# A change to a kernel

A Trainium2 kernel in raw Bass. Each change is traced through the code before it is run; then its result is given, and at the end why.

## The inputs

The reference program's inputs, by name, type and shape:

~~~text
L0_attn_x: float32 [4, 512, 128]
L0_attn_Wq: float32 [128, 128]
L0_attn_Wk: float32 [128, 128]
L0_attn_Wv: float32 [128, 128]
L0_attn_Wg: float32 [128, 128]
L0_attn_Wgk1: float32 [128, 16]
L0_attn_Wgk2: float32 [16, 128]
L0_attn_bgk2: float32 [128]
L0_attn_gamma: float32 [128]
L0_attn_beta: float32 [128]
L0_attn_Wout: float32 [128, 128]
L0_ffn_w1_w: float32 [512, 128]
L0_ffn_w1_s: float32 [512]
L0_ffn_w2_w: float32 [512, 128]
L0_ffn_w2_s: float32 [512]
L0_ffn_h1_w: float32 [512, 512]
L0_ffn_h1_s: float32 [512]
L0_ffn_h2_w: float32 [512, 512]
L0_ffn_h2_s: float32 [512]
L0_ffn_w3_w: float32 [128, 512]
L0_ffn_w3_s: float32 [128]
~~~

## The kernel

This version passes the check below. Parts that the changes do not touch are left out, as marked.

~~~python
from contextlib import ExitStack
import concourse.bass as bass
from concourse import mybir
P = 128
F32 = mybir.dt.float32
F32R = mybir.dt.float32r
ALU = mybir.AluOpType
ACT = mybir.ActivationFunctionType
EPS = 1e-5
GATE_SCALE = 1.0 / 16.0
SILU_SET, GELU_SET = "silu_and_others", "gelu_and_others"
def gla_ffn_kernel(nc, x, Wq, Wk, Wv, Wg, Wgk1, Wgk2, bgk2, gamma, beta, Wout,
                   w1_w, w1_s, w2_w, w2_s, h1_w, h1_s, h2_w, h2_s, w3_w, w3_s, out):
    B, L, HID = x.shape
    RANK = Wgk1.shape[1]
    D_HID = w1_w.shape[0]
    HEADS = 16
    DH = HID // HEADS
    TILES = L // P
    OB = D_HID // P
    assert HID == P and L == 512 and DH == 8 and OB == 4
    with ExitStack() as ctx:
        def sb(name, shape, dt=F32):
            return ctx.enter_context(nc.sbuf_tensor(name, shape, dt))
        def sem(name):
            return ctx.enter_context(nc.semaphore(name))
        def arena(name, nbytes, *tensors):
            base = -(-nc.sbuf_base // 32) * 32
            slab = sb(name, [P, nbytes // 4])
            return [nc.alloc_sbuf_tensor_at(n, shape, dt, offset=base + off) for n, shape, dt, off in tensors]
        ROW = L * 4
        x_hi, x_lo, f1_hi, f1_lo, lo_abs = arena(
            "place_f1", 2 * B * ROW, ("x_hi", [P, B, L], F32R, 0), ("x_lo", [P, B, L], F32R, B * ROW),
            ("f1_hi", [P, OB, L], F32R, 0), ("f1_lo", [P, OB, L], F32R, OB * ROW),
            ("lo_abs", [P, 2 * D_HID], F32, 0))
        h_raw, f2_hi, f2_lo = arena(
            "place_f2", 2 * OB * ROW, ("h_raw", [P, 2, OB, D_HID], F32, 0),
            ("f2_hi", [P, OB, L], F32R, 0), ("f2_lo", [P, OB, L], F32R, OB * ROW))
# ... lines 39 to 60 stand in the diff
        h_lo = sb("h_lo", [P, 2, OB, D_HID], F32R)
        w3_hi = sb("w3_hi", [P, OB, HID], F32R)
        w3_lo = sb("w3_lo", [P, OB, HID], F32R)
        ident = sb("ident", [P, P])
        center = sb("center", [P, P])
        rep = sb("rep", [P, DH, P], F32R)
        lo_sums = sb("lo_sums", [P, 6])
        lo_any = sb("lo_any", [P, 6])
        lo_flag = sb("lo_flag", [1, 1], mybir.dt.int32)
        ones = sb("ones", [P, 1])
# ... lines 71 to 76 left out
        z_a = sb("z_a", [P, 2, L])
        gate = sb("gate", [P, B, L])
# ... lines 79 to 90 left out
        x2 = sb("x2", [P, TILES, HID])
        x2_hi = sb("x2_hi", [P, L], F32R)
        x2_lo = sb("x2_lo", [P, L], F32R)
        SLOTS = 3
# ... lines 95 to 101 stand in the diff
        e_rstd = sb("e_rstd", [P, TILES])
        A = [ctx.enter_context(nc.psum_tensor(f"att{i}", [P, L], F32)) for i in range(4)]
        F = [ctx.enter_context(nc.psum_tensor(f"ffn{i}", [P, L], F32)) for i in range(4)]
        x_loaded = [sem(f"x_loaded{b}") for b in range(B)]
# ... lines 106 to 111 stand in the diff
        wout_loaded = sem("wout_loaded")
        w12_loaded = sem("w12_loaded")
        h1_loaded = sem("h1_loaded")
        h2_loaded = sem("h2_loaded")
        w3_loaded = sem("w3_loaded")
        consts_zero = sem("consts_zero")
        consts_ready = sem("consts_ready")
# ... lines 119 to 125 left out
        wT_hi_ready = sem("wT_hi_ready")
        wT_lo_ready = sem("wT_lo_ready")
        lo_summed = sem("lo_summed")
        lo_any_ready = sem("lo_any_ready")
# ... lines 130 to 133 left out
        beta_part_added = sem("beta_part_added")
        xT_ready = sem("xT_ready")
        x_hi_ready = sem("x_hi_ready")
        x_lo_ready = sem("x_lo_ready")
        kv_ready = sem("kv_ready")
        kv_copied = sem("kv_copied")
        z_ready = sem("z_ready")
        q_ready = sem("q_ready")
        g_ready = sem("g_ready")
        q_hi_ready = sem("q_hi_ready")
# ... lines 144 to 150 stand in the diff
        gate_ready = sem("gate_ready")
        u_ready = sem("u_ready")
        uT_ready = sem("uT_ready")
        q_rep_ready = sem("q_rep_ready")
        scanned = sem("scanned")
        y_ready = sem("y_ready")
# ... lines 157 to 200 left out
        def tile(j):
            return slice(j * P, (j + 1) * P)
        weight_banks = []
# ... lines 204 to 213 left out
        WB = len(weight_banks)
        lo_groups = [(w12_lo[:].rearrange("p n d -> p (n d)"), 2)]
# ... lines 216 to 229 left out
                return out_bank(layer, o)[:]
            return full[:, o % SLOTS]
        W3_BANK, Y_BANK = F[2], A[0]
        X_BANK = (A[0], F[0], F[1], F[2])
# ... lines 234 to 241 stand in the diff
        def _(sp):
            sp.dma_start(x_tok[:, 0], x_rows[0]).then_inc(x_loaded[0], 16)
            for n, w in enumerate((Wk, Wv)):
# ... lines 245 to 254 stand in the diff
            for n, w in enumerate((Wq, Wg)):
                sp.dma_start(proj_raw[:, 2 + n, :], w).then_inc(qg_w_loaded, 16)
            for b in range(2, B):
                sp.dma_start(x_tok[:, b], x_rows[b]).then_inc(x_loaded[b], 16)
            for n, w in enumerate((w1_w, w2_w)):
                sp.dma_start(w12_raw[:, n], w.rearrange("(o p) c -> p o c", p=P)).then_inc(w12_loaded, 16)
            sp.dma_start(wout[:], Wout).then_inc(wout_loaded, 16)
            sp.dma_start(h_raw[:, 0], h1_w.rearrange("(o p) c -> p o c", p=P)).then_inc(h1_loaded, 16)
            sp.dma_start(h_raw[:, 1], h2_w.rearrange("(o p) c -> p o c", p=P)).then_inc(h2_loaded, 16)
            sp.dma_start(w3_raw[:], w3_w).then_inc(w3_loaded, 16)
            def store_out(b):
                sp.wait_ge(out_ready, TILES * (b + 1) + 1)
                sp.dma_start(out_rows[b], out_tok[:, b]).then_inc(out_stored, 16)
# ... lines 268 to 271 left out
        def _(pool):
            nc.gpsimd.memset(ident[:], 0.0).then_inc(consts_zero, 1)
            nc.gpsimd.memset(rep_f[:], 0.0).then_inc(consts_zero, 1)
            nc.gpsimd.memset(center[:], -1.0 / P).then_inc(consts_zero, 1)
            pool.wait_ge(consts_zero, 1)
            nc.gpsimd.affine_select(out=ident[:], in_=ident[:], compare_op=ALU.not_equal, fill=1.0, base=0,
                                    pattern=[[-1, P]], channel_multiplier=1).then_inc(consts_ready, 1)
            pool.wait_ge(consts_zero, 2)
            rep_v = rep_f[:].rearrange("p k (h v) -> p k h v", v=DH)
            nc.gpsimd.affine_select(out=rep_v, in_=rep_v, compare_op=ALU.not_equal, fill=1.0, base=0,
                                    pattern=[[-1, DH], [-DH, HEADS], [0, DH]],
                                    channel_multiplier=1).then_inc(consts_ready, 1)
# ... lines 284 to 293 stand in the diff
                        if not (isinstance(b, int) and b == 0):
                            pool.wait_ge(uT_ready, DH * b)
                    pool.wait_ge(kv_copied, 2 * b + j // 2 + 1)
                    k_b = kv_tok[:, b, j, 0:HID].rearrange("p (h k) -> p k h", k=DH)
                    v_b = kv_tok[:, b, j, HID:2 * HID].rearrange("p (h v) -> p h v", v=DH)
                    nc.gpsimd.tensor_tensor(
# ... lines 300 to 309 stand in the diff
                    if k == 1:
                        if not (isinstance(b, int) and b == 0):
                            pool.wait_ge(oT_ready, b)
                        first = y[:, 0]
                    else:
                        pool.wait_ge(summed, (DH - 1) * b + k - 1)
                        first = o_acc[:]
                    nc.gpsimd.tensor_tensor(o_acc[:], first, y[:, k % 4], ALU.add).then_inc(summed, 1)
# ... lines 318 to 330 left out
            def rest(b, layer, o):
                pool.wait_ge(f1_hi_ready, OB * b + o + 1)
                pool.wait_ge(f1_ready, OB * b + o + 1)
                hi, lo = hidden[layer]
                nc.gpsimd.tensor_tensor(lo[:, o], full_block(layer, o), hi[:, o].bitcast(F32),
                                        ALU.subtract).then_inc(pool_rested, 1)
            def first_layer(b, f, follows):
                rest(b, 0, 0)
                rest(b, 0, 1)
                rest(b, 0, 2)
                if follows:
                    sum_over_k(b + 1, (1,))
                if f is not None:
                    e_rstd_of(f)
                if follows:
                    sum_over_k(b + 1, (2,))
            def step(a, f, follows):
# ... lines 348 to 352 left out
                    outer_products(a + 1, (1, 2))
                r_rstd_of(a)
                if follows:
# ... lines 356 to 369 stand in the diff
            r_rstd_of(0)
            outer_products(1, (3,))
            first_layer(0, None, True)
            with pool.Fori(0, B - 2) as i:
                step(i + 1, i, True)
            step(B - 1, B - 2, False)
            e_rstd_of(B - 1)
        @block.tensor
        def _(pe):
            def three_passes(ps, wh, wl, mh, ml, start=True, stop=True, before_lo=None):
                nc.tensor.matmul(ps, wh, mh, start=start, stop=False)
                nc.tensor.matmul(ps, wl, mh, start=False, stop=False)
                if before_lo is not None:
                    pe.wait_ge(*before_lo)
                return nc.tensor.matmul(ps, wh, ml, start=False, stop=stop)
            def transpose_x(b):
                pe.wait_ge(x_loaded[b], 16)
                for j in range(TILES):
                    last = nc.tensor.transpose(X_BANK[b][:, tile(j)], x_tok[:, b, j, :], ident[:])
                last.then_inc(xT_ready, 1)
            def project_kv(b):
                if b == 0:
                    pe.wait_ge(x_hi_ready, 1)
                    pe.wait_ge(x_lo_ready, 1)
                    pe.wait_ge(proj_lo_ready, 1)
                kv_h = proj_hi[:, 0:2, :].rearrange("p n c -> p (n c)")
# ... lines 396 to 402 stand in the diff
                        t = tile(2 * pair + half)
                        ps = KV_BANKS[b][pair][:, half * 2 * HID:(half + 1) * 2 * HID]
                        nc.tensor.matmul(ps, x_hi[:, b, t], kv_h, start=True, stop=False)
                        nc.tensor.matmul(ps, x_hi[:, b, t], kv_l, start=False, stop=False)
                        last = nc.tensor.matmul(ps, x_lo[:, b, t], kv_h, start=False, stop=True)
                    last.then_inc(kv_ready, 1)
            def project(b, n, bank, ready):
                three_passes(bank[:], proj_hi[:, n], proj_lo[:, n], x_hi[:, b], x_lo[:, b]).then_inc(ready, 1)
# ... lines 411 to 426 stand in the diff
                    if isinstance(b, int) and b == 0:
                        pe.wait_ge(q_lo_ready, 1)
                    else:
                        pe.wait_ge(x2_ready, TILES * b)
                        pe.wait_ge(e_sum_ready, b)
                elif k == 1:
                    if isinstance(b, int) and b == 0:
                        pe.wait_ge(kv_copied, 1)
                    else:
                        pe.wait_ge(x2_lo_ready, b)
                else:
                    pe.wait_ge(y_ready, DH * b + k - 1)
                nc.tensor.matmul(A[k % 2][:], rep[:, k], q_hi[:, b], start=True, stop=False)
                nc.tensor.matmul(A[k % 2][:], rep[:, k], q_lo[:, b], start=False, stop=True).then_inc(q_rep_ready, 1)
            def transpose_u(b, k):
                if k == 0:
                    pe.wait_ge(u_ready, TILES * (b + 1))
                    if not (isinstance(b, int) and b == 0):
# ... lines 445 to 451 stand in the diff
                    pe.wait_ge(scanned, DH * b + k - 1)
                for j in range(TILES):
                    last = nc.tensor.transpose(A[2 + k % 2][:, tile(j)], u_tok[:, j, k], ident[:])
                last.then_inc(uT_ready, 1)
            def transpose_o(b):
                pe.wait_ge(summed, (DH - 1) * (b + 1))
                for j in range(TILES):
                    last = nc.tensor.transpose(A[2][:, tile(j)], o_acc[:, tile(j)], ident[:])
                last.then_inc(oT_ready, 1)
            def center_o(b):
                nc.tensor.matmul(A[3][:], center[:], o_acc[:], start=True, stop=True).then_inc(centered, 1)
            def project_beta(b):
                pe.wait_ge(silu_g_ready, b + 1)
                pe.wait_ge(wout_beta_ready, 1)
                for j in range(TILES):
                    last = nc.tensor.matmul(G_BANK[b][:, tile(j)], silu_g[:, b, tile(j)], wout_beta[:], start=True, stop=True)
# ... lines 468 to 477 stand in the diff
                last.then_inc(x2T_ready, 1)
            def bank_read(b, layer, o):
                if layer == 0:
                    pe.wait_ge(f1_ready, OB * b + o + 1)
                else:
                    pe.wait_ge(gelu_ready, 2 * OB * b + OB * (layer - 1) + o + 1)
                if (layer, o) not in ON_POOL:
                    pe.wait_ge(*rested(b, layer, o))
            def ffn_in(b, o, with_lo):
                if o == 0:
                    pe.wait_ge(x2_hi_ready, b + 1)
                if o == 1:
                    pe.wait_ge(yT_ready, b + 1)
                if o >= 2:
                    pe.wait_ge(silu_a_ready, OB * b + o - 1)
                for n, ready in ((0, a_ready), (1, b_ready)):
                    bank = F[(2 * o + n) % 4]
                    if n == 1 and o >= 2:
                        bank_read(b, 0, o - 2)
                    nc.tensor.matmul(bank[:], w12_hi[:, n, tile(o)], x2_hi[:], start=True, stop=False)
                    if with_lo:
                        nc.tensor.matmul(bank[:], w12_lo[:, n, tile(o)], x2_hi[:], start=False, stop=False)
                    if o == 0 and n == 0:
                        pe.wait_ge(x2_lo_ready, b + 1)
                    nc.tensor.matmul(bank[:], w12_hi[:, n, tile(o)], x2_lo[:], start=False,
                                     stop=True).then_inc(ready, 1)
            def ffn_hidden(b, layer, o, with_lo):
                src_hi = hidden[layer - 1][0]
                bank = out_bank(layer, o)
# ... lines 507 to 522 left out
            def ffn_hidden_rest(b, layer, o):
                for c in range(OB):
                    pe.wait_ge(*rested(b, layer - 1, c))
                    last = nc.tensor.matmul(out_bank(layer, o)[:], h_hi[:, layer - 1, c, tile(o)],
                                            hidden[layer - 1][1][:, c], start=False, stop=(c == OB - 1))
                last.then_inc(hid_ready, 1)
            def ffn_out(b, with_lo):
# ... lines 530 to 535 left out
                for c in range(OB):
                    pe.wait_ge(*rested(b, 2, c))
                    last = nc.tensor.matmul(W3_BANK[:], w3_hi[:, c], f1_lo[:, c], start=False, stop=(c == OB - 1))
                last.then_inc(w3_ready, 1)
            def transpose_y(b):
                pe.wait_ge(yT_ready, b + 2)
                for j in range(TILES):
                    last = nc.tensor.transpose(Y_BANK[:, tile(j)], yT[:, tile(j)], ident[:])
                last.then_inc(y_tok_ready, 1)
# ... lines 545 to 562 stand in the diff
                ffn_in(b, 0, with_lo)
                ffn_in(b, 1, with_lo)
                if f is not None:
                    transpose_y(f)
                ffn_in(b, 2, with_lo)
                ffn_in(b, 3, with_lo)
                if follows:
                    replicate_q(b + 1, 0)
                    replicate_q(b + 1, 1)
                    transpose_u(b + 1, 2)
                    replicate_q(b + 1, 2)
                    transpose_u(b + 1, 3)
# ... lines 575 to 609 left out
            def rows(with_lo):
                with pe.Fori(0, B - 2) as i:
                    step(i + 1, i, with_lo, True)
                step(B - 1, B - 2, with_lo, False)
                for layer in (1, 2):
                    for o in range(OB):
                        ffn_hidden(B - 1, layer, o, with_lo)
                        ffn_hidden_rest(B - 1, layer, o)
                ffn_out(B - 1, with_lo)
# ... lines 619 to 630 stand in the diff
            transpose_x(1)
            transpose_u(0, 0)
            transpose_u(0, 1)
# ... lines 634 to 648 stand in the diff
                elif k == 5:
                    project_kv(1)
                elif k == 6:
                    project_q(1)
            project_kv(2)
            project_q(2)
# ... lines 655 to 687 stand in the diff
                rows(False)
        @block.scalar
        def _(act):
            def round_x(b):
                act.wait_ge(xT_ready, b + 1)
                nc.scalar.copy(x_hi[:, b], X_BANK[b][:]).then_inc(x_hi_ready, 1)
            def copy_kv(b):
                for pair in range(2):
                    act.wait_ge(kv_ready, 2 * b + pair + 1)
                    nc.scalar.copy(kv_tok[:, b, 2 * pair:2 * pair + 2, :].rearrange("p j c -> p (j c)"),
                                   KV_BANKS[b][pair][:]).then_inc(kv_copied, 1)
            def round_q(b):
                act.wait_ge(q_ready, b + 1)
                nc.scalar.copy(q_hi[:, b], Q_BANK[b][:]).then_inc(q_hi_ready, 1)
            def log_part(b):
                act.wait_ge(z_ready, b + 1)
# ... lines 704 to 710 stand in the diff
                nc.scalar.activation(z, z, ACT.Ln, bias=1.0).then_inc(z_ln_ready, 1)
            def gates(b):
                act.wait_ge(z_log_ready, b + 1)
                nc.scalar.activation(gate[:, b], gate[:, b], ACT.Exp, scale=GATE_SCALE).then_inc(gate_ready, 1)
            def silu_of_g(b):
                act.wait_ge(g_ready, b + 1)
                nc.scalar.activation(silu_g[:, b], G_BANK[b][:], ACT.Silu).then_inc(silu_g_ready, 1)
            def fold_beta():
                act.wait_ge(wout_loaded, 16)
                nc.scalar.activation(wout_beta[:], wout[:], ACT.Identity, scale=beta_col).then_inc(wout_beta_ready, 1)
            def keep_x2(b):
                act.wait_ge(x2_ready, TILES * (b + 1))
                nc.scalar.copy(x_tok[:, b], x2[:]).then_inc(x2_kept, 1)
            def round_x2(b):
                act.wait_ge(x2T_ready, b + 1)
                if not (isinstance(b, int) and b == 0):
                    act.wait_ge(b_ready, OB * b)
                nc.scalar.copy(x2_hi[:], A[1][:]).then_inc(x2_hi_ready, 1)
# ... lines 729 to 736 left out
            def ffn_round(b, o):
                act.wait_ge(f1_ready, OB * b + o + 1)
                nc.scalar.copy(f1_hi[:, o], full_block(0, o)).then_inc(f1_hi_ready, 1)
            def ffn_gelu(b, layer, o):
# ... lines 741 to 744 left out
                bank = out_bank(layer, o)
# ... lines 746 to 753 left out
            def out_normalise(b):
                act.wait_ge(e_rstd_ready, b + 1)
                act.wait_ge(e_shift_ready, b + 1)
                for j in range(TILES):
                    nc.scalar.activation(out_tok[:, b, j], out_tok[:, b, j], ACT.Identity, scale=e_rstd[:, j:j + 1],
                                         bias=e_shift[:, j:j + 1]).then_inc(out_ready, 1)
            def sum_lo(n):
                if n == 0:
                    act.wait_ge(g_ready, 2)
                lo, banks = lo_groups[n]
                act.wait_ge(wT_lo_ready, banks)
                if n >= 1:
                    act.wait_ge(lo_summed, n)
                nc.scalar.activation(lo_abs[:, 0:lo.shape[1]], lo.bitcast(F32), ACT.Abs,
# ... lines 768 to 781 stand in the diff
            def step(a, f):
                for o in range(OB):
                    ffn_gelu(f, 1, o)
# ... lines 785 to 791 left out
                first_layer(a, f)
            nc.scalar.preload_act_table_set("natural_log_exp_and_others")
            round_x(0)
            act.wait_ge(kv_w_loaded, 32)
            nc.scalar.copy(proj_hi[:, 0:2], proj_raw[:, 0:2]).then_inc(proj_hi_ready, 1)
            act.wait_ge(gk1T_ready, 1)
# ... lines 798 to 804 stand in the diff
            nc.scalar.copy(vec_cols[:], F[3][:, 0:VECS]).then_inc(vecs_ready, 1)
            act.wait_ge(qg_w_loaded, 32)
            nc.scalar.copy(proj_hi[:, 2:4], proj_raw[:, 2:4]).then_inc(proj_hi_ready, 1)
            act.wait_ge(vecs_ready, 1)
# ... lines 809 to 824 left out
            copy_kv(2)
            round_q(2)
            silu_of_g(0)
# ... lines 828 to 845 stand in the diff
            sum_lo(3)
            weight_bank_hi(9)
            weight_bank_hi(10)
            sum_lo(4)
            sum_lo(5)
            act.wait_ge(lo_summed, len(lo_groups))
# ... lines 852 to 862 left out
        def _(dve):
            def rest_of_x(b):
                dve.wait_ge(x_hi_ready, b + 1)
                nc.vector.tensor_tensor(x_lo[:, b], X_BANK[b][:], x_hi[:, b].bitcast(F32),
                                        ALU.subtract).then_inc(x_lo_ready, 1)
            def outer_product(j):
                dve.wait_ge(kv_copied, j // 2 + 1)
                k_b = kv_tok[:, 0, j, 0:HID].rearrange("p (h k) -> p k h", k=DH)
                v_b = kv_tok[:, 0, j, HID:2 * HID].rearrange("p (h v) -> p h v", v=DH)
                nc.vector.tensor_tensor(
# ... lines 873 to 882 stand in the diff
                                        ALU.subtract).then_inc(q_lo_ready, 1)
            def scan(b, k):
                dve.wait_ge(uT_ready, DH * b + k + 1)
                if k == 0:
                    dve.wait_ge(gate_ready, b + 1)
                if k >= 2:
                    dve.wait_ge(y_ready, DH * b + k - 1)
                elif not (isinstance(b, int) and b == 0):
                    dve.wait_ge(y_ready, DH * b)
                nc.vector.tensor_tensor_scan(state[:, k % 2], gate[:, b], A[2 + k % 2][:], 0.0,
                                             ALU.mult, ALU.add).then_inc(scanned, 1)
            def read_out(b, k):
                dve.wait_ge(q_rep_ready, DH * b + k + 1)
                dve.wait_ge(scanned, DH * b + k + 1)
                if k >= 4:
                    dve.wait_ge(summed, (DH - 1) * b + max(k - 4, 1))
                elif not (isinstance(b, int) and b == 0):
                    dve.wait_ge(summed, (DH - 1) * b)
                nc.vector.tensor_tensor(y[:, k % 4], A[k % 2][:], state[:, k % 2], ALU.mult).then_inc(y_ready, 1)
# ... lines 902 to 918 left out
            def add_beta_part(b):
                dve.wait_ge(beta_part_ready, b + 1)
                row = x_tok[:, b].rearrange("p j c -> p (j c)")
                nc.vector.tensor_tensor(row, G_BANK[b][:], row, ALU.add).then_inc(beta_part_added, 1)
# ... lines 923 to 950 left out
            def ffn_product(b, o):
                bank = F[(2 * o + 1) % 4]
                dve.wait_ge(b_ready, OB * b + o + 1)
                dve.wait_ge(silu_a_ready, OB * b + o + 1)
                nc.vector.scalar_tensor_tensor(full_block(0, o), bank[:], scales[:, 1, o:o + 1], full[:, o % SLOTS],
                                               ALU.mult, ALU.mult).then_inc(f1_ready, 1)
            def rest(b, layer, o):
                if (layer, o) in ON_POOL:
                    return
                if layer == 0:
                    dve.wait_ge(f1_hi_ready, OB * b + o + 1)
                else:
                    dve.wait_ge(gelu_ready, 2 * OB * b + OB * (layer - 1) + o + 1)
                hi, lo = hidden[layer]
                nc.vector.tensor_tensor(lo[:, o], full_block(layer, o), hi[:, o].bitcast(F32),
                                        ALU.subtract).then_inc(dve_rested, 1)
            def add_x2(b):
                dve.wait_ge(y_tok_ready, b + 1)
                dve.wait_ge(x2_kept, b + 1)
                nc.vector.tensor_tensor(out_tok[:, b].rearrange("p j c -> p (j c)"), Y_BANK[:],
                                        x_tok[:, b].rearrange("p j c -> p (j c)"), ALU.add).then_inc(e_sum_ready, 1)
            def e_statistics(b):
                dve.wait_ge(e_sum_ready, b + 2)
                dve.sem_inc(stats_seen, 1)
                statistics(b, out_tok[:, b].rearrange("p j c -> p (j c)"), e_stats, e_stats_ready, e_mv, e_mv_ready,
                           e_var, e_var_ready)
                nc.vector.tensor_scalar(e_minus[:], e_mv[:, :, 0], -1.0, 1.0, ALU.mult,
# ... lines 978 to 990 stand in the diff
                if f is not None:
                    add_x2(f)
                ffn_product(b, 2)
                if follows:
                    read_out(b + 1, 0)
                ffn_product(b, 3)
                if follows:
                    scan(b + 1, 2)
                    read_out(b + 1, 1)
                if f is not None:
                    e_statistics(f)
                rest(b, 0, 3)
                if follows:
                    scan(b + 1, 3)
                    read_out(b + 1, 2)
            def step(a, f, follows):
# ... lines 1007 to 1032 left out
                first_layer(a, f, follows)
            rest_of_x(0)
            dve.wait_ge(proj_hi_ready, 1)
            nc.vector.tensor_tensor(proj_lo[:, 0:2], proj_raw[:, 0:2], proj_hi[:, 0:2].bitcast(F32),
                                    ALU.subtract).then_inc(proj_lo_ready, 1)
# ... lines 1038 to 1104 stand in the diff
            last_row = B - 1
            for layer in (1, 2):
                for o in range(OB):
                    rest(last_row, layer, o)
# ... lines 1109 to 1128 left out
~~~

## The check

Each version is built for the chip and then run in the instruction-level simulator with its race detector on. The run must end, and the outputs must be finite and agree with the reference within bounds. A version can fail by a data race, a semaphore race, a deadlock, NaN or inf, wrong values, a read of memory that it has not written, or a refusal by the build. The simulator fills memory that was never written with NaN and refuses most reads of bytes that still belong to an earlier tile.

## Change 1, to the kernel above

~~~diff
--- before.py
+++ after.py
@@ -39,22 +39,25 @@
         w12_raw, w3_raw, out_tok = arena(
             "place_out", B * ROW, ("w12_raw", [P, 2, OB, HID], F32, 0), ("w3_raw", [P, D_HID], F32, 2 * ROW),
             ("out_tok", [P, B, TILES, HID], F32, 0))
-        rep_f, y = arena(
-            "place_y", 4 * ROW, ("rep_f", [P, DH, P], F32, 0), ("y", [P, 4, L], F32, 0))
+        rep_f, ones_f, y = arena(
+            "place_y", 4 * ROW, ("rep_f", [P, DH, P], F32, 0), ("ones_f", [1, L], F32, 3 * ROW), ("y", [P, 4, L], F32, 0))
         x_tok = sb("x_tok", [P, B, TILES, HID])
         proj_raw = sb("proj_raw", [P, 4, HID])
         proj_hi = sb("proj_hi", [P, 5, HID], F32R)
         proj_lo = sb("proj_lo", [P, 5, HID], F32R)
         wgk1 = sb("wgk1", [P, RANK])
         wgk1T = sb("wgk1T", [RANK, HID])
+        bias_row = sb("bias_row", [1, HID])
+        bias_hi = sb("bias_hi", [1, HID], F32R)
+        bias_lo = sb("bias_lo", [1, HID], F32R)
         wgk2 = sb("wgk2", [RANK, HID])
         wout = sb("wout", [P, HID])
         wout_beta = sb("wout_beta", [P, HID])
-        VECS = 4 * OB + 4
+        VECS = 4 * OB + 3
         vec_rows = sb("vec_rows", [VECS, P])
         vec_cols = sb("vec_cols", [P, VECS])
         scales = vec_cols[:, 0:4 * OB].rearrange("p (n o) -> p n o", o=OB)
-        w3_col, bgk2_col, gamma_col, beta_col = (vec_cols[:, 4 * OB + n:4 * OB + n + 1] for n in range(4))
+        w3_col, gamma_col, beta_col = (vec_cols[:, 4 * OB + n:4 * OB + n + 1] for n in range(3))
         w12_hi = sb("w12_hi", [P, 2, D_HID], F32R)
         w12_lo = sb("w12_lo", [P, 2, D_HID], F32R)
         h_hi = sb("h_hi", [P, 2, OB, D_HID], F32R)
@@ -95,7 +98,7 @@
         full = sb("full", [P, SLOTS, L])
         e_minus = sb("e_minus", [P, TILES])
         e_shift = sb("e_shift", [P, TILES])
-        yT = sb("yT", [P, L])
+        ones_row, yT = arena("place_yT", ROW, ("ones_row", [1, L], F32R, 0), ("yT", [P, L], F32, 0))
         e_stats = sb("e_stats", [P, TILES, 6])
         e_mv = sb("e_mv", [P, TILES, 2])
         e_var = sb("e_var", [P, TILES])
@@ -106,6 +109,8 @@
         kv_w_loaded = sem("kv_w_loaded")
         qg_w_loaded = sem("qg_w_loaded")
         gk_loaded = sem("gk_loaded")
+        bias_hi_ready = sem("bias_hi_ready")
+        bias_lo_ready = sem("bias_lo_ready")
         vecs_loaded = sem("vecs_loaded")
         vecs_turned = sem("vecs_turned")
         vecs_ready = sem("vecs_ready")
@@ -144,7 +149,6 @@
         q_lo_ready = sem("q_lo_ready")
         silu_g_ready = sem("silu_g_ready")
         z_abs_ready = sem("z_abs_ready")
-        z_min_ready = sem("z_min_ready")
         z_exp_ready = sem("z_exp_ready")
         z_ln_ready = sem("z_ln_ready")
         z_log_ready = sem("z_log_ready")
@@ -234,8 +238,8 @@
         Z_BANK = (A[3], F[3], F[0], F[1])
         KV_BANKS = ((A[1], A[2]), (F[3], F[2]), (F[3], F[2]), (F[3], F[2]))
         Q_BANK = (A[0], F[0], F[0], F[0])
-        G_BANK = (F[1],) * B
-        W_BANK = (F[2], F[3], F[0])
+        G_BANK = (F[1], F[2], F[3], F[0])
+        W_BANK = (A[0],) + (A[1],) * 4 + (F[1], F[2], F[3], F[0], F[1], F[2])
         U_ON_DVE = (2, 3)
         block = ctx.enter_context(nc.Block())
         @block.sync
@@ -245,10 +249,11 @@
                 sp.dma_start(proj_raw[:, n, :], w).then_inc(kv_w_loaded, 16)
             sp.dma_start(wgk1[:], Wgk1).then_inc(gk_loaded, 16)
             sp.dma_start(wgk2[:], Wgk2).then_inc(gk_loaded, 16)
+            sp.dma_start(bias_row[:], bgk2.rearrange("(o p) -> o p", p=P)).then_inc(gk_loaded, 16)
             for n, v in enumerate((w1_s, w2_s, h1_s, h2_s)):
                 sp.dma_start(vec_rows[n * OB:(n + 1) * OB, :],
                              v.rearrange("(o p) -> o p", p=P)).then_inc(vecs_loaded, 16)
-            for n, v in enumerate((w3_s, bgk2, gamma, beta)):
+            for n, v in enumerate((w3_s, gamma, beta)):
                 sp.dma_start(vec_rows[4 * OB + n:4 * OB + n + 1, :],
                              v.rearrange("(o p) -> o p", p=P)).then_inc(vecs_loaded, 16)
             sp.dma_start(x_tok[:, 1], x_rows[1]).then_inc(x_loaded[1], 16)
@@ -284,10 +289,11 @@
             nc.gpsimd.memset(half_neg[:], -0.5).then_inc(consts_ready, 1)
             nc.gpsimd.memset(eps[:], EPS).then_inc(consts_ready, 1)
             nc.gpsimd.memset(ones[:], 1.0).then_inc(consts_ready, 1)
+            nc.gpsimd.memset(ones_f[:], 1.0).then_inc(consts_ready, 1)
             pool.wait_ge(consts_zero, 3)
             nc.gpsimd.affine_select(out=center[:], in_=center[:], compare_op=ALU.not_equal, fill=1.0 - 1.0 / P, base=0,
                                     pattern=[[-1, P]], channel_multiplier=1).then_inc(consts_ready, 1)
-            pool.wait_ge(consts_ready, 6)
+            pool.wait_ge(consts_ready, 7)
             def outer_products(b, tiles):
                 for j in tiles:
                     if j == 0:
@@ -300,10 +306,6 @@
                         u_tok[:, j].rearrange("p k (h v) -> p k h v", v=DH),
                         v_b.unsqueeze(1).to_broadcast([P, DH, HEADS, DH]),
                         k_b.unsqueeze(3).to_broadcast([P, DH, HEADS, DH]), ALU.mult).then_inc(u_ready, 1)
-            def log_gate(b):
-                pool.wait_ge(z_min_ready, b + 1)
-                pool.wait_ge(z_ln_ready, b + 1)
-                nc.gpsimd.tensor_tensor(gate[:, b], gate[:, b], z_a[:, b % 2], ALU.subtract).then_inc(z_log_ready, 1)
             def sum_over_k(b, ks):
                 for k in ks:
                     pool.wait_ge(y_ready, DH * b + k + 1)
@@ -356,14 +358,7 @@
                     outer_products(a + 1, (3,))
                 first_layer(a, f, follows)
             outer_products(0, [j for j in range(TILES) if j not in U_ON_DVE])
-            log_gate(0)
-            log_gate(1)
-            sum_over_k(0, (1,))
-            sum_over_k(0, (2,))
-            log_gate(2)
-            sum_over_k(0, (3,))
-            log_gate(3)
-            sum_over_k(0, range(4, DH))
+            sum_over_k(0, range(1, DH))
             outer_products(1, (0,))
             o_rstd_of(0)
             outer_products(1, (1, 2))
@@ -396,7 +391,7 @@
                 kv_l = proj_lo[:, 0:2, :].rearrange("p n c -> p (n c)")
                 for pair in range(2):
                     if b == 1:
-                        pe.wait_ge(*((z_min_ready, 2), (x_lo_ready, 4))[pair])
+                        pe.wait_ge(*((z_log_ready, 2), (x_lo_ready, 4))[pair])
                     elif b >= 2:
                         pe.wait_ge(kv_copied, 2 * (b - 1) + pair + 1)
                     for half in range(2):
@@ -411,16 +406,22 @@
             def project_z(b):
                 pe.wait_ge(proj_lo_ready, 2)
                 pe.wait_ge(x_lo_ready, b + 1)
-                project(b, 4, Z_BANK[b], z_ready)
+                pe.wait_ge(bias_hi_ready, 2)
+                pe.wait_ge(bias_lo_ready, 1)
+                bank = Z_BANK[b][:]
+                nc.tensor.matmul(bank, bias_hi[:], ones_row[:], start=True, stop=False)
+                nc.tensor.matmul(bank, bias_lo[:], ones_row[:], start=False, stop=False)
+                three_passes(bank, proj_hi[:, 4], proj_lo[:, 4], x_hi[:, b], x_lo[:, b],
+                             start=False).then_inc(z_ready, 1)
             def project_q(b):
                 pe.wait_ge(proj_lo_ready, 3)
                 if b == 1:
-                    pe.wait_ge(z_min_ready, 3)
+                    pe.wait_ge(z_log_ready, 3)
                 elif b >= 2:
                     pe.wait_ge(q_lo_ready, b)
                 project(b, 2, Q_BANK[b], q_ready)
             def project_g(b):
-                pe.wait_ge(*((z_min_ready, 4) if b == 0 else (beta_part_added, b)))
+                pe.wait_ge(*((z_log_ready, 4), (kv_copied, 2 * B), (kv_copied, 2 * B - 1), (q_lo_ready, B))[b])
                 project(b, 3, G_BANK[b], g_ready)
             def replicate_q(b, k):
                 if k == 0:
@@ -445,7 +446,7 @@
                         pe.wait_ge(o_stats_ready, TILES * b)
                 elif k == 1:
                     if isinstance(b, int) and b == 0:
-                        pe.wait_ge(z_min_ready, 1)
+                        pe.wait_ge(z_log_ready, 1)
                     else:
                         pe.wait_ge(gated, b)
                 else:
@@ -468,10 +469,14 @@
                 last.then_inc(beta_part_ready, 1)
             def project_out(b):
                 pe.wait_ge(gated, b + 1)
+                if isinstance(b, int) and b == 0:
+                    pe.wait_ge(wT_lo_ready, 1)
                 for j in range(TILES):
                     last = nc.tensor.matmul(A[0][:, tile(j)], og[:, tile(j)], wout[:], start=True, stop=True)
                 last.then_inc(r_ready, 1)
             def transpose_x2(b):
+                if isinstance(b, int) and b == 0:
+                    pe.wait_ge(wT_lo_ready, 5)
                 for j in range(TILES):
                     pe.wait_ge(x2_ready, TILES * b + j + 1)
                     last = nc.tensor.transpose(A[1][:, tile(j)], x2[:, j], ident[:])
@@ -545,18 +550,16 @@
             def weight_bank(n):
                 blocks, _, _, loaded = weight_banks[n]
                 pe.wait_ge(*loaded)
-                if n < 3:
-                    pe.wait_ge(*((kv_copied, 2 * B), (kv_copied, 2 * B - 1), (q_lo_ready, B))[n])
-                else:
-                    pe.wait_ge(wT_lo_ready, n - 2)
+                pe.wait_ge(*((y_ready, DH - 1), (y_ready, DH), (wT_lo_ready, 2), (wT_lo_ready, 3), (wT_lo_ready, 4),
+                             (beta_part_added, 1), (beta_part_added, 2), (beta_part_added, 3), (beta_part_added, 4),
+                             (wT_lo_ready, 6), (wT_lo_ready, 7))[n])
                 for j, w in enumerate(blocks):
-                    last = nc.tensor.transpose(W_BANK[n % 3][:, tile(j)], w, ident[:])
+                    last = nc.tensor.transpose(W_BANK[n][:, tile(j)], w, ident[:])
                 last.then_inc(wT_ready, 1)
             def count_lo():
                 pe.wait_ge(lo_any_ready, 1)
-                bank_read(0, 0, OB - 1)
                 for n in range(len(lo_groups)):
-                    last = nc.tensor.matmul(F[3][0:1, 0:1], lo_any[:, n:n + 1], ones[:], start=(n == 0),
+                    last = nc.tensor.matmul(A[1][0:1, 0:1], lo_any[:, n:n + 1], ones[:], start=(n == 0),
                                             stop=(n == len(lo_groups) - 1))
                 last.then_inc(lo_count_ready, 1)
             def first_layer(b, f, with_lo, follows):
@@ -619,12 +622,12 @@
                 transpose_y(B - 1)
             pe.wait_ge(consts_ready, 1)
             transpose_x(0)
-            pe.wait_ge(gk_loaded, 32)
+            pe.wait_ge(gk_loaded, 48)
             nc.tensor.transpose(A[3][0:RANK, 0:P], wgk1[:], ident[:]).then_inc(gk1T_ready, 1)
             pe.wait_ge(gk1T_copied, 1)
             nc.tensor.matmul(A[3][:, P:2 * P], wgk1T[:], wgk2[:], start=True, stop=True).then_inc(gk12_ready, 1)
             project_kv(0)
-            pe.wait_ge(vecs_loaded, 16 * 8)
+            pe.wait_ge(vecs_loaded, 16 * 7)
             nc.tensor.transpose(F[3][:, 0:VECS], vec_rows[:], ident[0:VECS, 0:VECS]).then_inc(vecs_turned, 1)
             project_z(0)
             project_q(0)
@@ -634,15 +637,16 @@
             pe.wait_ge(rep_ready, 1)
             replicate_q(0, 0)
             replicate_q(0, 1)
+            transpose_u(0, 2)
+            replicate_q(0, 2)
+            transpose_x(2)
             pe.wait_ge(vecs_ready, 1)
             project_z(1)
-            transpose_x(2)
-            for k in range(2, DH):
+            for k in range(3, DH):
                 transpose_u(0, k)
                 replicate_q(0, k)
-                if k == 2:
+                if k == 3:
                     transpose_x(3)
-                elif k == 3:
                     project_z(2)
                 elif k == 4:
                     project_z(3)
@@ -655,33 +659,38 @@
             project_g(0)
             project_kv(3)
             project_q(3)
+            weight_bank(0)
+            weight_bank(1)
             project_beta(0)
             transpose_o(0)
             center_o(0)
-            weight_bank(0)
             project_g(1)
-            weight_bank(1)
+            weight_bank(2)
+            project_g(2)
             project_out(0)
-            weight_bank(2)
+            project_g(3)
+            weight_bank(3)
             project_beta(1)
-            weight_bank(3)
-            project_g(2)
             weight_bank(4)
             project_beta(2)
+            project_beta(3)
             weight_bank(5)
-            project_g(3)
-            weight_bank(6)
-            project_beta(3)
             transpose_x2(0)
-            for n in range(7, WB):
+            for n in range(6, WB):
                 weight_bank(n)
             transpose_u(1, 0)
             transpose_u(1, 1)
             pe.wait_ge(wT_lo_ready, WB)
-            first_layer(0, None, True, True)
+            for o in range(OB):
+                ffn_in(0, o, True)
             count_lo()
+            replicate_q(1, 0)
+            transpose_u(1, 2)
             pe.wait_ge(lo_flag_ready, 1)
             has_lo = pe.value_load(lo_flag[0:1, 0:1], min_val=0, max_val=1)
+            replicate_q(1, 1)
+            replicate_q(1, 2)
+            transpose_u(1, 3)
             with pe.If(has_lo):
                 rows(True)
             with pe.Else():
@@ -704,7 +713,7 @@
                 if b >= 2:
                     act.wait_ge(z_log_ready, b - 1)
                 z = z_a[:, b % 2]
-                nc.scalar.activation(z, Z_BANK[b][:], ACT.Abs, bias=bgk2_col).then_inc(z_abs_ready, 1)
+                nc.scalar.activation(z, Z_BANK[b][:], ACT.Abs).then_inc(z_abs_ready, 1)
                 act.wait_ge(z_abs_ready, b + 1)
                 nc.scalar.activation(z, z, ACT.Exp, scale=-1.0).then_inc(z_exp_ready, 1)
                 act.wait_ge(z_exp_ready, b + 1)
@@ -768,14 +777,14 @@
                                      accum_out=lo_sums[:, n:n + 1]).then_inc(lo_summed, 1)
             def weight_bank_hi(n):
                 act.wait_ge(wT_ready, n + 1)
-                nc.scalar.copy(weight_banks[n][1], W_BANK[n % 3][:]).then_inc(wT_hi_ready, 1)
+                nc.scalar.copy(weight_banks[n][1], W_BANK[n][:]).then_inc(wT_hi_ready, 1)
             def first_layer(b, f):
                 for o in range(OB):
                     ffn_silu(b, o)
                     if o >= 1:
                         ffn_round(b, o - 1)
+                ffn_round(b, OB - 1)
                 nc.scalar.preload_act_table_set(GELU_SET)
-                ffn_round(b, OB - 1)
                 keep_x2(b)
                 if f is not None:
                     out_normalise(f)
@@ -798,7 +807,10 @@
             nc.scalar.copy(wgk1T[:], A[3][0:RANK, 0:P]).then_inc(gk1T_copied, 1)
             act.wait_ge(gk12_ready, 1)
             nc.scalar.copy(proj_hi[:, 4], A[3][:, P:2 * P]).then_inc(proj_hi_ready, 1)
-            act.wait_ge(consts_ready, 2)
+            act.wait_ge(gk_loaded, 48)
+            nc.scalar.copy(bias_hi[:], bias_row[:]).then_inc(bias_hi_ready, 1)
+            act.wait_ge(consts_ready, 7)
+            nc.scalar.copy(ones_row[:], ones_f[:]).then_inc(bias_hi_ready, 1)
             nc.scalar.copy(rep[:], rep_f[:]).then_inc(rep_ready, 1)
             copy_kv(0)
             act.wait_ge(vecs_turned, 1)
@@ -828,18 +840,18 @@
             copy_kv(3)
             round_q(3)
             weight_bank_hi(0)
+            weight_bank_hi(1)
             silu_of_g(1)
-            weight_bank_hi(1)
             weight_bank_hi(2)
+            silu_of_g(2)
+            silu_of_g(3)
             sum_lo(0)
             weight_bank_hi(3)
-            silu_of_g(2)
             weight_bank_hi(4)
             sum_lo(1)
             weight_bank_hi(5)
-            silu_of_g(3)
+            round_x2(0)
             weight_bank_hi(6)
-            round_x2(0)
             sum_lo(2)
             weight_bank_hi(7)
             weight_bank_hi(8)
@@ -873,10 +885,10 @@
                     u_tok[:, j].rearrange("p k (h v) -> p k h v", v=DH),
                     v_b.unsqueeze(1).to_broadcast([P, DH, HEADS, DH]),
                     k_b.unsqueeze(3).to_broadcast([P, DH, HEADS, DH]), ALU.mult).then_inc(u_ready, 1)
-            def min_z(b):
-                dve.wait_ge(z_abs_ready, b + 1)
-                nc.vector.tensor_scalar(gate[:, b], Z_BANK[b][:], bgk2_col, 0.0, ALU.add,
-                                        ALU.min).then_inc(z_min_ready, 1)
+            def log_gate(b):
+                dve.wait_ge(z_ln_ready, b + 1)
+                nc.vector.scalar_tensor_tensor(gate[:, b], Z_BANK[b][:], 0.0, z_a[:, b % 2], ALU.min,
+                                               ALU.subtract).then_inc(z_log_ready, 1)
             def rest_of_q(b):
                 dve.wait_ge(q_hi_ready, b + 1)
                 nc.vector.tensor_tensor(q_lo[:, b], Q_BANK[b][:], q_hi[:, b].bitcast(F32),
@@ -978,13 +990,13 @@
                                         ALU.mult).then_inc(e_minus_ready, 1)
             def flag_lo():
                 dve.wait_ge(lo_count_ready, 1)
-                nc.vector.tensor_scalar(lo_flag[:], F[3][0:1, 0:1], 1.0, 0.0, ALU.min,
+                nc.vector.tensor_scalar(lo_flag[:], A[1][0:1, 0:1], 1.0, 0.0, ALU.min,
                                         ALU.max).then_inc(lo_flag_ready, 1)
                 dve.wait_ge(lo_flag_ready, 1)
             def weight_bank_lo(n):
                 dve.wait_ge(wT_hi_ready, n + 1)
                 _, hi, lo, _ = weight_banks[n]
-                nc.vector.tensor_tensor(lo, W_BANK[n % 3][:], hi.bitcast(F32), ALU.subtract).then_inc(wT_lo_ready, 1)
+                nc.vector.tensor_tensor(lo, W_BANK[n][:], hi.bitcast(F32), ALU.subtract).then_inc(wT_lo_ready, 1)
             def first_layer(b, f, follows):
                 ffn_product(b, 0)
                 ffn_product(b, 1)
@@ -1038,67 +1050,74 @@
             dve.wait_ge(proj_hi_ready, 2)
             nc.vector.tensor_tensor(proj_lo[:, 4], A[3][:, P:2 * P], proj_hi[:, 4].bitcast(F32),
                                     ALU.subtract).then_inc(proj_lo_ready, 1)
+            dve.wait_ge(bias_hi_ready, 1)
+            nc.vector.tensor_tensor(bias_lo[:], bias_row[:], bias_hi[:].bitcast(F32),
+                                    ALU.subtract).then_inc(bias_lo_ready, 1)
             outer_product(U_ON_DVE[0])
             dve.wait_ge(proj_hi_ready, 3)
             nc.vector.tensor_tensor(proj_lo[:, 2:4], proj_raw[:, 2:4], proj_hi[:, 2:4].bitcast(F32),
                                     ALU.subtract).then_inc(proj_lo_ready, 1)
-            dve.wait_ge(vecs_ready, 1)
-            min_z(0)
             outer_product(U_ON_DVE[1])
+            log_gate(0)
             rest_of_q(0)
             rest_of_x(1)
             scan(0, 0)
             scan(0, 1)
             read_out(0, 0)
+            read_out(0, 1)
             scan(0, 2)
-            read_out(0, 1)
-            min_z(1)
             rest_of_x(2)
             scan(0, 3)
             read_out(0, 2)
             rest_of_x(3)
+            log_gate(1)
             scan(0, 4)
             read_out(0, 3)
-            min_z(2)
             scan(0, 5)
             read_out(0, 4)
-            min_z(3)
+            log_gate(2)
             scan(0, 6)
             read_out(0, 5)
+            log_gate(3)
             scan(0, 7)
             read_out(0, 6)
             read_out(0, 7)
             rest_of_q(1)
             rest_of_q(2)
             rest_of_q(3)
+            weight_bank_lo(0)
+            weight_bank_lo(1)
             o_statistics(0)
             apply_gate(0)
             add_beta_part(0)
-            weight_bank_lo(0)
-            weight_bank_lo(1)
+            weight_bank_lo(2)
             add_x(0)
-            weight_bank_lo(2)
+            weight_bank_lo(3)
             add_beta_part(1)
-            weight_bank_lo(3)
             x2_normalise(0)
             weight_bank_lo(4)
             add_beta_part(2)
+            add_beta_part(3)
             rest_of_x2(0)
-            weight_bank_lo(5)
-            weight_bank_lo(6)
-            add_beta_part(3)
-            for n in range(7, WB):
+            for n in range(5, WB):
                 weight_bank_lo(n)
             scan(1, 0)
             scan(1, 1)
-            dve.wait_ge(lo_summed, len(lo_groups))
-            nc.vector.tensor_scalar(lo_any[:], lo_sums[:], 0.0, 1.0, ALU.not_equal, ALU.mult).then_inc(lo_any_ready, 1)
             dve.wait_ge(wT_lo_ready, WB)
             dve.sem_inc(out_ready, 1)
             dve.sem_inc(e_sum_ready, 1)
             dve.sem_inc(yT_ready, 1)
-            first_layer(0, None, True)
+            dve.wait_ge(lo_summed, len(lo_groups))
+            nc.vector.tensor_scalar(lo_any[:], lo_sums[:], 0.0, 1.0, ALU.not_equal, ALU.mult).then_inc(lo_any_ready, 1)
+            for o in range(OB):
+                ffn_product(0, o)
             flag_lo()
+            rest(0, 0, OB - 1)
+            read_out(1, 0)
+            scan(1, 2)
+            read_out(1, 1)
+            scan(1, 3)
+            read_out(1, 2)
             with dve.Fori(0, B - 2) as i:
                 step(i + 1, i, True)
             step(B - 1, B - 2, False)
~~~

### Trace

1. Hunks in order.
- Arenas: `ones_f` [1, L] at byte 3*ROW of `place_y`. `bias_row`, `bias_hi`, `bias_lo` are new, and `VECS` goes from 20 to 19.
- `ones_row` overlays `yT` at offset 0. Semaphores `bias_hi_ready` and `bias_lo_ready` are added; `z_min_ready` is removed.
- `G_BANK` = (F1, F2, F3, F0); `W_BANK` has 11 entries.
- sync: a third `gk_loaded` DMA, and 7 vector DMAs.
- pool: memset of `ones_f`, count 7, `log_gate` removed, `sum_over_k` merged.
- tensor: bias matmuls in `project_z`, new waits in `project_kv`, `project_q`, `project_g`, `transpose_u`, `project_out`, `transpose_x2`, `weight_bank`; `count_lo` moves to A[1]; row 0's first layer is split.
- scalar: bias and ones rounding, reordered banks, `ffn_round` before the preload.
- vector: `log_gate` replaces `min_z`, `bias_lo`, reordering, `rest(0, 0, OB - 1)` after `flag_lo`.

2. Bias algebra. Before, the log-sigmoid was min(z+b, 0) minus ln(1+exp(-|z+b|)). Now the bank holds z+b: ones_row [1,512] moving, bias_hi [1,128] stationary, K=1, output [128,512]. The first matmul has start=True and `three_passes` has `start=False`, so the five matmuls form one group. `nc.vector.scalar_tensor_tensor(gate, Z_BANK, 0.0, z_a, ALU.min, ALU.subtract)` gives min(z,0)-z_a. It has one PSUM tensor and one SBUF tensor, which is legal. F32R operands are paired with F32R, and both bias tensors start at partition 0.

3. Are the bias bytes ready? `gk_loaded` waits of 48 cover all three DMAs, on PE and on ACT. `bias_row` takes [1,128] from `bgk2.rearrange("(o p) -> o p", p=P)`, where o=1. `bias_hi_ready` reaches 1 by the bias copy and 2 by the ones copy, both on ACT. DVE waits for 1, and ACT's queue is strict FIFO, so the first increment is the bias copy's. PE waits for 2 and `bias_lo_ready` 1. Closed.

4. `ones_f` spans 3*ROW to 4*ROW, partition 0; `rep_f` is 8*128*4 = 4096 bytes = 2*ROW, so they do not overlap. `y[:, 3]` is first written by `read_out(0, 3)`. ACT reads `ones_f` before `rep[:]` is copied. `rep_ready` is waited by PE before `replicate_q(0, 0)`, and y needs `q_rep_ready`; the ones copy is earlier on ACT. For a strict detector, PE has also waited `bias_hi_ready` 2 in `project_z(0)`, so DVE inherits the order through `q_rep_ready`.

5. `consts_ready`: seven increments now exist: ident, rep, `half_neg`, eps, ones, `ones_f`, center. ACT's 7 covers all of them. DVE's reads of such constants are later. PE's `wait_ge(consts_ready, 1)` asks which increment comes first. ident and rep selects are both on Pool, in the passing code as well; completion is after all eight cores, and the queue is FIFO. The change leaves that wait alone. `center[:]` is read by `center_o` long after, and PE's `bias_hi_ready` wait carries 7.

6. `ones_row` against `yT`. Last reader is `project_z(3)`, on PE. First writer of `yT` is ACT in row 0's FFN tail, after `w3_ready` in the step. PE order covers this. ACT's write happened before PE's reads.

7. PE banks at the start. `transpose_x` uses A0, F0, F1, F2 and `Z_BANK` is (A3, F3, F0, F1). `project_z(0)` in A3 overwrites the gk product at A3[:, P:2P]: `proj_lo_ready` 2 covers DVE's read, and that followed ACT's copy by `proj_hi_ready` 2. `project_z(1)` in F3 waits for `vecs_ready`. `project_z(2)` in F0 needs `x_lo_ready` 3, while `X_BANK[1]` = F0 was read by `rest_of_x(1)`, count 2. `project_z(3)` in F1 needs count 4, after count 3 freed F1. `transpose_x(3)` writes F2, which is fresh.

8. Loop on PE: u(0,0), u(0,1), q0, q1, u2, q2, `transpose_x(2)`, z1; k=3: u3, q3, x(3), z2; k=4: u4, q4, z3; k=5: u5, q5, kv1; k=6: u6, q6, q1-projection; k=7. `transpose_u(0, 1)` writes A3 and needs `z_log_ready` 1. `log_gate(0)` on DVE needs `z_ln_ready` 1 and `z_ready`. Before that DVE does `outer_product(3)`, which needs `kv_copied` 2; ACT does `copy_kv(0)` before log_part. No cycle.
`transpose_u(0, 0)` writes A2, read by `copy_kv(0)`; its wait is `u_ready` 4, and u tiles 2 and 3 follow `kv_copied` 2.

9. DVE: `scan(0,0)`, `scan(0,1)`, `read_out(0,0)`, `read_out(0,1)`, `scan(0,2)`. u2 on PE needs `scanned` 1; q2 needs `y_ready` 1. `scan(0,2)` needs `y_ready` 1. `rest_of_x(2)` needs `x_hi_ready` 3, i.e. PE's x(2), reached after q2. `scan(0,3)` needs u3: PE has passed z1, which waits `x_lo_ready` 2, done. `read_out(0,2)` passes. `rest_of_x(3)` needs PE's x(3): q3 needs `y_ready` 2, met. Then `log_gate(1)`: `z_ln_ready` 2 needs z1. But ACT's order between `round_x(2)`, `round_x(3)` and `log_part(1)` lies in omitted lines 809-824. z1 depends only on `x_lo_ready` 2, so ACT can do `log_part(1)` at any place.
z2 needs `x_lo_ready` 3, done before `scan(0,3)`. `scan(0,4)` needs u4: PE u4 needs `scanned` 4 at most; fine. `read_out(0,3)` done; q4 needs `y_ready` 3, done. z3 needs `x_lo_ready` 4, which is done before `log_gate(1)`. u5 needs `scanned` 4; q5 needs `y_ready` 4.
`scan(0,5)` and `read_out(0,4)` follow, and `log_gate(2)` needs z2. kv1 pair 0 waits `z_log_ready` 2, done. `scan(0,6)` needs u6, after kv1: pair 1 waits `x_lo_ready` 4. `log_gate(2)` precedes u7 through `z_log_ready` 3 in project_q(1). `scan(0,6)`, `read_out(0,5)`, `log_gate(3)`, `scan(0,7)`. Closed, apart from ACT's omitted order. If ACT waited `kv_ready` 3 before `log_part(2)` or `log_part(3)`: kv1 needs only `z_log_ready` 2, and `project_q(1)` needs 3. Those lines are unchanged and not printed.

10. z_a double buffer: `log_part(b)` waits `z_log_ready` b-1 for b>=2. `log_part(3)` needs 2, from `log_gate(1)`. `log_gate` reads the Z bank while ACT's Abs has finished, since `z_ln_ready` follows it. F3's kv1 writes follow `z_log_ready` 2; the F0 write of `project_q(1)` follows 3. F2 of kv1 follows `rest_of_x(3)`.

11. `gate` consumer: `gates(b)` waits `z_log_ready` b+1, now from DVE. Are gates for row 0 needed in `scan(0,0)`? DVE has done `log_gate(0)` before. If ACT ran gates only after all log parts, as Exp in the same table set, `scan(0,0)` would wait on `gate_ready` 1 while `log_part(1)` needs z1. PE reaches z1 only after `replicate_q(0, 2)`, which waits `y_ready` 1, which needs `scan(0,0)`. Before, PE did z1 right after q1, ahead of u2. So an ACT order `log_part(1)` before `gates(0)` would hang. The printed lines do not show ACT's order there (809-824), and they are untouched. `vecs_ready` precedes them, so this stays open but unproven. The same holds for `gates(1)` before `round_x(3)`, since `log_gate(1)` now follows `rest_of_x(3)`.

12. `G_BANK` waits. g(0) in F1 follows `z_log_ready` 4. g(1) in F2 follows `kv_copied` 8, row 3's pair 1 in F2. g(2) in F3 follows 7, pair 0. g(3) in F0 follows `q_lo_ready` 4. `project_beta(b)` follows `silu_g_ready` b+1. All match.

13. `W_BANK` waits.
- n=0, A0: `y_ready` 7 is `read_out(0, 6)`, the last reader of A0. n=1, A1: 8.
- n=2, 3, 4 on A1: `wT_lo_ready` 2, 3, 4.
- n=5 to 8 on F1, F2, F3, F0: `beta_part_added` 1 to 4.
- n=9 on F1: 6, the lo of bank 5. n=10 on F2: 7.
- `project_out(0)` in A0 waits 1; `transpose_x2(0)` in A1 waits 5.

14. Three-engine order there. DVE: lo0, lo1, o_statistics, apply_gate, beta0, lo2, add_x, lo3, beta1, normalise, lo4, beta2, beta3, `rest_of_x2`, lo5. ACT: hi0, hi1, silu1, hi2, silu2, silu3, `sum_lo(0)`, hi3, hi4, `sum_lo(1)`, hi5, `round_x2`, hi6. PE: wb2 needs lo1; g2; out0 needs `gated` 1; g3; wb3 needs lo2, whose hi2 precedes silu2. wb4 needs lo3; wb5 needs beta0; x2T needs lo4. `rest_of_x2` needs `round_x2`, which needs hi5, from wb5, ahead of x2T on PE. No cycle. `sum_lo(0)` writes `lo_abs`, 4096 bytes over x_hi rows 0 and 1, after `g_ready` 2; PE's MATMULs complete in order.

15. `count_lo` in A1: `ffn_in(0, 0)` waited `x2_lo_ready` 1, so both readers of A1 are finished. `replicate_q(1, 1)` rewrites A1 only after `lo_flag_ready` 1. `replicate_q(1, 0)` in A0 follows `x2_ready` 4, and DVE's `e_sum_ready` increment precedes the products. u(1,2) needs `scanned` 9, done earlier. ffn o=2 and o=3 need rests of blocks 0 and 1, both on Pool's `rest`. DVE then runs flag, rest 3, `read_out(1, 0)`; q(1,2) needs `y_ready` 9. It resolves.

16. The dropped `bank_read(0, 0, 3)` protected only F3 for the old count. F3's next write is in the hidden layers, where the waits are left out; other rows never had this extra wait, and those lines must serve them too.

17. DVE lost its direct `vecs_ready` wait. PE holds `vecs_ready` before z1, and DVE receives `z_ln_ready` 2 through ACT before using columns. The GELU preload moved past a copy, and the Trainium skill says copy is filler in every set. Growth in SBUF is 3*512 bytes, while `yT` keeps its size.

18. Weighing. No printed line gives a fault. The riskiest new access is the count in A[1], closed by `pe.wait_ge(x2_lo_ready, b + 1)` before it and `pe.wait_ge(lo_flag_ready, 1)` after. The residual risk is a deadlock from ACT's unprinted order in steps 9 and 11. The forecast is a pass.

Verdict before the run: it passes the check (chance of passing: 79 in 100).

### Result

The version passed the check.

## Why change 1 passed

A near version failed with a semaphore race:

~~~text
SemaphoreRace: PE (I-401) waits for semaphore $106 gk_loaded >= 32, which can be met by SP (I-71) (incremented it to 16), SP (I-72) (incremented it to 32) and also by SP (I-72) (incremented it to 32), SP (I-73) (incremented it to 48): on hardware the wait may pass after either.
~~~

From that version to this one:

~~~diff
--- before.py
+++ after.py
@@ -623,5 +623,5 @@
             pe.wait_ge(consts_ready, 1)
             transpose_x(0)
-            pe.wait_ge(gk_loaded, 32)
+            pe.wait_ge(gk_loaded, 48)
             nc.tensor.transpose(A[3][0:RANK, 0:P], wgk1[:], ident[:]).then_inc(gk1T_ready, 1)
             pe.wait_ge(gk1T_copied, 1)
@@ -808,4 +808,5 @@
             act.wait_ge(gk12_ready, 1)
             nc.scalar.copy(proj_hi[:, 4], A[3][:, P:2 * P]).then_inc(proj_hi_ready, 1)
+            act.wait_ge(gk_loaded, 48)
             nc.scalar.copy(bias_hi[:], bias_row[:]).then_inc(bias_hi_ready, 1)
             act.wait_ge(consts_ready, 7)
~~~

The change adds a third DMA to a semaphore whose old target was 32: `sp.dma_start(bias_row[:], ...).then_inc(gk_loaded, 16)`. The three loads, `wgk1`, `wgk2` and `bias_row`, now bring `gk_loaded` to 3 × 16 = 48.

In the near version PE still had `pe.wait_ge(gk_loaded, 32)`. The message says that I-71 and I-72, or I-72 and I-73, could meet it, so the wait did not name two particular loads. I-73 is likely the `bias_row` load. PE could then transpose `wgk1` before it had landed. ACT also had no wait of its own before `nc.scalar.copy(bias_hi[:], bias_row[:])`. Its path through `gk12_ready` carried only PE's 32.

`pe.wait_ge(gk_loaded, 48)` and `act.wait_ge(gk_loaded, 48)` can pass only after every increment. DVE's read of `bias_row` follows through `bias_hi_ready` 1.

The deciding rule is in the message, that different increments must not be able to meet one wait. The Trainium skill's DMA page supports it: completion is not FIFO per issuing engine, and a shared semaphore can fill from a later DMA.

On a chip. No chip run of this version is shown, and a pass in the simulator leaves that open.

The trace in hindsight. Step 3 decided it: 48 covers all three loads on PE and ACT. It did not spell out what a target of 32 would allow.

Step 9 is false in "z1 depends only on `x_lo_ready` 2, so ACT can do `log_part(1)` at any place". z1 also stands behind `replicate_q(0, 2)`, which needs `y_ready` 1 and so `gate_ready` 1, as step 11 says.

Step 15 is false in "need rests of blocks 0 and 1, both on Pool's `rest`". `bank_read` skips the rested wait for blocks in `ON_POOL`, leaving `f1_ready` 1 and 2.

Steps 9, 11 and 16 leaned on left-out lines. The pass settles the deadlock doubt over ACT's order for the simulator.

To carry over. When a DMA is added to a shared semaphore, recount every wait on it. A target below the new total can be met by different loads, unless each load it does not count is ordered after the wait or after the loads it counts, and each new reader needs an ordering that carries a count covering its load.
